# A change to a kernel

A Trainium2 kernel in raw Bass. Each change is traced through the code before it is run; then its result is given, and at the end why.

## The inputs

The reference program's inputs, by name, type and shape:

~~~text
x: float32 [2, 1024, 2048]
ctx_4096: float32 [2, 2048, 2048]
g_xattn: float32 [1]
g_ffn: float32 [1]
L0_xattn_x1_scale: float32 [1]
L0_xattn_x1_zp: float32 [1]
L0_xattn_x2_scale: float32 [1]
L0_xattn_x2_zp: float32 [1]
L0_ffn_route_w: float32 [8, 2048]
L0_ffn_A: float32 [8, 16, 2048]
L0_ffn_Bw: float32 [8, 2048, 16]
~~~

## The kernel

This version passes the check below. Parts that the changes do not touch are left out, as marked.

~~~python
from contextlib import ExitStack
import numpy as np
import concourse.bass as bass
from concourse import mybir
P = 128
B, M, D = 2, 1024, 2048
CTX = 2048
E, R = 8, 16
ER = E * R
TB = M // P
T = B * TB
KC = D // P
NW = 512
NB = D // NW
PIECES = 4
PK = KC // PIECES
WC = ER + E
GK = KC // 4
# ... lines 19 to 22 left out
TINY = 1e-30
G = 4
# ... lines 25 to 35 stand in the diff
def build(nc, x, ctx, g_x, g_f, x1_scale, x1_zp, x2_scale, x2_zp, route_w, A, Bw, out):
    f32, bf16, f16 = mybir.dt.float32, mybir.dt.bfloat16, mybir.dt.float16
# ... lines 38 to 47 left out
    with st:
# ... lines 49 to 52 left out
        def sem(name):
            return st.enter_context(nc.semaphore(name))
        s_x_loaded = [sem("x_loaded0"), sem("x_loaded1"), sem("x_loaded2"), sem("x_loaded3")]
# ... lines 56 to 59 left out
        s_b_loaded = sem("b_loaded")
        s_stored = [sem("stored0"), sem("stored1"), sem("stored2"), sem("stored3")]
# ... lines 62 to 64 left out
        s_idf_made = sem("idf_made")
# ... lines 66 to 68 left out
        s_eid_ready = sem("eid_ready")
# ... lines 70 to 80 left out
        s_cd_done = sem("cd_done")
        s_kdd_done = sem("kdd_done")
# ... lines 83 to 90 stand in the diff
        s_r_high = sem("r_high")
        s_a_low = sem("a_low")
        s_r_low = sem("r_low")
        s_b_permuted = sem("b_permuted")
        s_b_turned = sem("b_turned")
        s_b_raw = sem("b_raw")
# ... lines 97 to 105 left out
        s_bn1_done = sem("bn1_done")
        s_stats1 = sem("stats1")
# ... lines 108 to 111 left out
        s_affine1 = sem("affine1")
        s_q1_ready = sem("q1_ready")
# ... lines 114 to 120 stand in the diff
        s_bn2_done = sem("bn2_done")
        s_stats2 = sem("stats2")
# ... lines 123 to 126 left out
        s_y_ready = sem("y_ready")
        s_y_turned = sem("y_turned")
        s_y_high = sem("y_high")
        s_y_split = sem("y_split")
        s_yhi_made = sem("yhi_made")
        s_yf_made = sem("yf_made")
        s_ylo_made = sem("ylo_made")
        s_yhiT_loaded = sem("yhiT_loaded")
        s_yloT_loaded = sem("yloT_loaded")
# ... lines 136 to 162 left out
        c8 = sb("c8", [P, 3, PIECES, PK * NW], i8)
# ... lines 164 to 170 left out
        WT = sb("WT", [P, KC, 2 * WC], f16)
# ... lines 172 to 186 left out
        idf = sb("idf", [P, P], f32)
# ... lines 188 to 192 left out
        diag = pick
        diag8 = sb("diag8", [E, E], f32)
# ... lines 195 to 208 left out
        bn1 = sb("bn1", [P, 2, NB, 6], f32)
        bn2 = sb("bn2", [P, G, NB, 6], f32)
        mv1 = sb("mv1", [P, T, 2], f32)
# ... lines 212 to 219 left out
        wmax = sb("wmax", [P, 3], f32)
        rmax = sb("rmax", [E, 3], f32)
# ... lines 222 to 225 left out
        turn = [bank("turn0"), bank("turn1")]
        turnb = [t[:, :].bitcast(bf16) for t in turn]
        hp = bank("hp")
        wp = bank("wp")
# ... lines 230 to 232 left out
        a_nat = b_nat = c8f[1]
        b_raw = b_nat
        r_nat, b_perm = xs[0:E, 4, :], xs[:, 4, :]
        ynq = yn[:, :, :].rearrange("p a n -> p (a n)").bitcast(bf16)
        early = [yT[:, :, :, :].rearrange("p a k m -> p (a k m)").bitcast(f32), y[:, :], stage[:, 0, :], stage[:, 1, :]]
        def xcol(t, c0, c1):
            return xs[:, HOME[t], c0:c1] if HOME[t] < 5 else c8f[HOME[t] - 5][:, c0:c1]
        def q1T(t):
            if t in (2, 3):
                return ynq[:, (t - 2) * D:(t - 1) * D].rearrange("p (k m) -> p k m", k=KC)
            return qa[:, t % 2, :, :]
# ... lines 244 to 253 left out
        def in_q2(piece):
            nb, q = piece // PIECES % NB, piece % PIECES
# ... lines 256 to 262 stand in the diff
                return s_b_raw, 3 + b
            return s_y_split, 4 * YP[t] + 3 + b
        block_ = st.enter_context(nc.Block())
        @block_.sync
        def _(sp):
            def load_x(t):
                sp.dma_start(xcol(t, 0, D), x_t[t]).then_inc(s_x_loaded[t % 4], 16)
            def load_ctx(piece):
                b, nb, q = piece // EARLY, piece // PIECES % NB, piece % PIECES
                emptied = piece - 4 if piece < EARLY + 2 else piece - 2
                if piece in (EARLY, EARLY + 1):
                    emptied = piece - 2
                if emptied >= 0:
                    sp.wait_ge(s_ctx_affine, emptied + 1)
                sp.dma_start(place(piece).rearrange("p (c n) -> p c n", c=PK),
                             ctx_k[b, :, q * PK:(q + 1) * PK, nb * NW:(nb + 1) * NW]).then_inc(landed(piece)[0], 16)
            def load_x_after(t, gone):
                sp.wait_ge(s_stored[gone % 4], 16 * (gone // 4 + 1))
                load_x(t)
            def store(t):
# ... lines 283 to 297 stand in the diff
            load_ctx(0)
            load_ctx(1)
            load_ctx(2)
# ... lines 301 to 312 left out
            sp.wait_ge(s_a_turned, 4)
            sp.dma_start(b_nat.rearrange("p (e j r) -> p e (j r)", e=E, r=R),
                         B_v.rearrange("p e j r -> p e (j r)")).then_inc(s_b_loaded, 16)
            load_ctx(16)
            load_ctx(17)
# ... lines 318 to 341 stand in the diff
                        sp.wait_ge(s_ctx_ready, EARLY + 2 * (nb + 1))
                        sp.wait_ge(s_ctx_ready_act, 2 * (nb + 1))
                        load_x(t + 2)
# ... lines 345 to 360 stand in the diff
                sp.wait_ge(s_outp_read, NB * (T - 1) + 2 * (half + 1))
                sp.dma_start(out_t[T - 1][:, half * D // 2:(half + 1) * D // 2],
                             xcol(T - 1, half * D // 2, (half + 1) * D // 2)).then_inc(s_half_stored, 16)
# ... lines 364 to 367 left out
        def _(pool):
# ... lines 369 to 407 left out
            def widen_ctx(piece):
                if piece >= EARLY:
                    pool.wait_ge(s_main_done, UNIT[TB - 1, piece // PIECES % NB] + 1)
                pool.wait_ge(s_ctx_affine, piece + 1)
                pool.tensor_copy(in_q2(piece), c8_of(piece)).then_inc(s_ctx_ready, 1)
            def widen_x(t):
                pool.wait_ge(s_affine1, t + 1)
                pool.wait_ge(s_q1_seen, t)
                if t <= QD:
                    pool.wait_ge(s_q1T_turned, 2 * t)
                else:
# ... lines 419 to 436 stand in the diff
            second_norm(2)
            second_norm(3)
            first_norm(5)
# ... lines 440 to 461 left out
        def _(act):
# ... lines 463 to 466 left out
            def affine_ctx(piece):
                act.wait_ge(landed(piece)[0], landed(piece)[1])
                if 4 <= piece < EARLY + PIECES:
                    act.wait_ge(s_ctx_ready, piece - 3)
# ... lines 471 to 477 stand in the diff
                   .then_inc(s_ctx_affine, 1)
            def widen_ctx(piece):
                act.wait_ge(s_main_done, UNIT[TB - 1, piece // PIECES % NB] + 1)
                act.wait_ge(s_ctx_affine, piece + 1)
                act.activation(in_q2(piece), c8_of(piece), ACT.Copy).then_inc(s_ctx_ready_act, 1)
            def affine_x(t):
                act.wait_ge(s_norm1, t + 1)
                if t:
# ... lines 486 to 504 stand in the diff
                    act.wait_ge(s_y_turned, 4 * t)
                act.activation(y[:, :], xcol(t, 0, D), ACT.Identity, bias=sc2[:, t, 2:3], scale=sc2[:, t, 1:2])\
                   .then_inc(s_y_ready, 1)
            def norm_group(g):
# ... lines 509 to 515 stand in the diff
                act.wait_ge(s_y_turned, 4 * YP[t] + g + 1)
                if g == 0 and t:
                    act.wait_ge(s_h_done, t)
                act.activation(yT[:, 0, GK * g:GK * (g + 1), :].rearrange("p k m -> p (k m)"), turn[g % 2][:, :],
# ... lines 520 to 534 stand in the diff
                act.wait_ge(s_h_done, t + 1)
                act.activation(hs[:, :], hp[:, WC:2 * WC], ACT.Copy).then_inc(s_hs_done, 1)
            def take_wh(t):
                act.wait_ge(s_wh_turned, t + 1)
                act.activation(whT[:, :, :].rearrange("p a m -> p (a m)"), wph[:, 0:2 * P], ACT.Copy)\
                   .then_inc(s_whT_ready, 1)
# ... lines 541 to 545 left out
            affine_x(1)
            affine_ctx(2)
            affine_ctx(3)
            affine_x(2)
# ... lines 550 to 643 stand in the diff
                    widen_ctx(EARLY + 2 * PIECES + 2)
                    widen_ctx(EARLY + 2 * PIECES + 3)
            take_h(T - 2)
# ... lines 647 to 653 left out
            high_part(T - 1, 2)
            high_part(T - 1, 3)
            take_h(T - 1)
# ... lines 657 to 662 stand in the diff
            dve.reciprocal(inv[:, :], par[:, 0:2]).then_inc(s_inv_done, 1)
            dve.tensor_scalar(zpc[:, :], par[:, 2:4], ZC, None, ALU.subtract).then_inc(s_zpc_ready, 1)
            dve.tensor_scalar(dz[:, :], par[:, 2:4], -1.0, ZC, ALU.mult, ALU.add).then_inc(s_dz_done, 1)
            dve.tensor_scalar(nz[:, :], par[:, 2:4], ZC, None, ALU.not_equal).then_inc(s_nz_done, 1)
            dve.wait_ge(s_inv_done, 1)
# ... lines 668 to 680 stand in the diff
            dve.tensor_tensor(cc[:, :], c12[:, 0:1], th[:, 0:1], ALU.mult).then_inc(s_cc_done, 1)
            dve.wait_ge(s_cc_done, 1)
            dve.wait_ge(s_dz_done, 1)
            dve.tensor_scalar(cd[:, :], dz[:, :], cc[:, :], None, ALU.mult).then_inc(s_cd_done, 1)
# ... lines 685 to 695 left out
            def take_q1T(t):
                for half in range(2):
                    dve.wait_ge(s_q1T_turned, 2 * t + half + 1)
                    dve.tensor_copy(q1T(t)[:, half * KC // 2:(half + 1) * KC // 2, :].rearrange("p k m -> p (k m)"),
                                    turnb[half]).then_inc(s_q1T_dve, 1)
            def scale_of(dst, src, step):
                dve.tensor_reduce(dst[:, 0:1], src, AX.X, ALU.max, apply_absolute_value=True).then_inc(step, 1)
                dve.wait_ge(step, 1)
                dve.tensor_scalar(dst[:, 1:2], dst[:, 0:1], 1.0 / WS, TINY, ALU.mult, ALU.max).then_inc(step, 1)
# ... lines 705 to 715 stand in the diff
                dve.tensor_scalar(wsc[:, 1:2], bmax[:, 1:2], wsc[:, 0:1], None, ALU.mult).then_inc(s_wsc_step, 1)
                dve.tensor_scalar(rsc[:, :], rmax[:, 1:2], 1.0 / YS, None, ALU.mult).then_inc(s_wsc_step, 1)
                dve.wait_ge(s_wsc_step, 3)
                dve.tensor_scalar(diag[:, :], idf[:, :], wsc[:, 1:2], None, ALU.mult).then_inc(s_diag_ready, 1)
# ... lines 720 to 727 left out
            def see_q1(t):
                with dve.If(other_zp != 0):
                    row_sums(t)
                    dve.sem_inc(s_passed, 1)
                    dve.nop()
                dve.sem_inc(s_q1_seen, 1)
# ... lines 734 to 746 left out
            def tile_terms(t):
                with dve.If(other_zp != 0):
                    row_sums(t)
                    for nb in range(NB):
                        add_terms(t, nb)
                    dve.sem_inc(s_passed, 1)
                    dve.nop()
                dve.sem_inc(s_q1_seen, 1)
            def add_main(t, nb):
                c0, c1 = nb * NW, (nb + 1) * NW
                n = UNIT[t, nb]
                dve.wait_ge(s_main_done, n + 1)
                dve.scalar_tensor_tensor(out=xcol(t, c0, c1), in0=mainp[n % 2][:, :], scalar=cc[:, :],
                                         in1=xcol(t, c0, c1), op0=ALU.mult, op1=ALU.add).then_inc(s_main_added, 1)
                dve.wait_ge(s_main_added, n + 1)
                dve.bn_stats(bn2[:, t % G, nb, :], xcol(t, c0, c1)).then_inc(s_bn2_done, 1)
            def stats2_sum(t):
                dve.wait_ge(s_bn2_done, UNIT[t, NB - 1] + 1)
                dve.bn_aggr(mv2[:, t, :], bn2[:, t % G, :, :].rearrange("p a b -> p (a b)")).then_inc(s_stats2, 1)
            def low_part(t, g):
                dve.wait_ge(s_y_high, 4 * YP[t] + g + 1)
                span = slice(GK * g, GK * (g + 1))
# ... lines 769 to 777 stand in the diff
                dve.wait_ge(s_hs_done, n)
                dve.tensor_tensor(hl[:, :], hp[:, 0:WC], hs[:, :], ALU.add).then_inc(s_h_read, 1)
                dve.wait_ge(s_h_read, n)
                dve.tensor_tensor(hl[:, :], hl[:, :], wscale[:, :], ALU.mult).then_inc(s_hl_done, 1)
# ... lines 782 to 804 left out
                dve.scalar_tensor_tensor(out=whs[:, 1, :], in0=wh[:, :], scalar=am[:, 2:3], in1=whs[:, 0, :],
                                         op0=ALU.mult, op1=ALU.subtract).then_inc(s_wh_ready, 1)
                dve.wait_ge(s_tsc_done, n)
            def add_experts(t, g):
                dve.wait_ge(s_out_done, NB * t + g + 1)
# ... lines 810 to 823 stand in the diff
            widen_x(2)
            see_q1(2)
            take_q1T(2)
# ... lines 827 to 879 stand in the diff
            dve.wait_ge(s_scales_spread, 1)
# ... lines 881 to 942 stand in the diff
                gate(t - 2)
                add_main(t, 0)
                low_rows(t - 1)
                add_main(t, 1)
                add_experts(t - 2, 0)
                add_experts(t - 2, 1)
                add_main(t, 2)
                add_experts(t - 2, 2)
# ... lines 951 to 956 stand in the diff
            add_experts(T - 2, 1)
            add_experts(T - 2, 2)
            add_experts(T - 2, 3)
# ... lines 960 to 965 left out
        def _(pe):
# ... lines 967 to 978 left out
            def turn_q1(t):
                pe.wait_ge(s_q1_ready, t + 1)
                for half in range(2):
                    wait_turn("q", t, half)
                    for k in range(KC // 2):
                        c = half * KC // 2 + k
                        last = pe.transpose(turnb[half][:, k * P:(k + 1) * P], q1[:, c * P:(c + 1) * P], idb[:, :])
# ... lines 986 to 1006 stand in the diff
                if c == 0:
# ... lines 1008 to 1012 left out
                for j in range(4):
                    last = pe.transpose(turn[c % 2][:, j * P:(j + 1) * P], bj[:, 4 * c + j], idf[:, :])
# ... lines 1015 to 1027 left out
            def column_sums(t, blocks):
                with pe.If(other_zp != 0):
                    for nb in blocks:
# ... lines 1031 to 1034 left out
                        for k in range(KC):
                            last = pe.matmul(wp[:, :], onesb[:, :], q2[:, nb, k, :], start=(k == 0), stop=(k == KC - 1))
# ... lines 1037 to 1040 left out
            def unit(t, nb, between):
                n = UNIT[t, nb]
# ... lines 1043 to 1052 stand in the diff
                    pe.wait_ge(s_main_added, n - 1)
                for run in range(4):
                    if t in (0, TB):
                        wait_piece(t // TB, nb, run)
                    for k in range(4 * run, 4 * run + 4):
                        last = pe.matmul(mainp[n % 2][:, :], q1T(t)[:, k, :], q2[:, nb, k, :],
                                         start=(k == 0), stop=(k == KC - 1))
                    if run == 3:
# ... lines 1061 to 1071 stand in the diff
                    pe.wait_ge(s_y_split, 4 * YP[t] + g - 1)
                for k in range(GK):
                    c = GK * g + k
                    last = pe.transpose(turn[g % 2][:, k * P:(k + 1) * P], y[:, c * P:(c + 1) * P], idf[:, :])
# ... lines 1076 to 1082 left out
            def h_group(t, g):
                if g == 0 and t:
                    pe.wait_ge(s_h_read, t)
                pe.wait_ge(s_y_split, 4 * YP[t] + g + 1)
                for c in range(GK * g, GK * (g + 1)):
                    h_high(c)
                    last = h_low(c)
                if g == 3:
# ... lines 1091 to 1100 stand in the diff
            def turn_wh(t):
                pe.wait_ge(s_wh_ready, t + 1)
                for part in range(2):
                    last = pe.transpose(wph[:, part * P:(part + 1) * P], whs[:, part, :], idh[:, :])
                last.then_inc(s_wh_turned, 1)
            def expert_product(t, g):
# ... lines 1107 to 1117 left out
            def plain(run):
# ... lines 1119 to 1122 left out
            def in_10(run):
                if run == 2:
                    turn_q1(2)
            def in_21(run):
# ... lines 1127 to 1220 stand in the diff
            unit(4, 2, in_42)
            unit(4, 3, in_43)
            column_sums(5, range(NB))
# ... lines 1224 to 1230 stand in the diff
                        turn_wh(t - 2)
                    if run == 3:
                        expert_product(t - 2, 0)
                def unit2(run):
                    if run in (1, 3):
                        expert_product(t - 2, (run + 1) // 2)
# ... lines 1237 to 1251 stand in the diff
                expert_product(T - 2, g)
            turn_y(T - 1, 0)
            turn_y(T - 1, 1)
# ... lines 1255 to 1278 left out
~~~

## The check

Each version is built for the chip and then run in the instruction-level simulator with its race detector on. The run must end, and the outputs must be finite and agree with the reference within bounds. A version can fail by a data race, a semaphore race, a deadlock, NaN or inf, wrong values, a read of memory that it has not written, or a refusal by the build. The simulator fills memory that was never written with NaN and refuses most reads of bytes that still belong to an earlier tile.

## Change 1, to the kernel above

~~~diff
--- before.py
+++ after.py
@@ -25,11 +25,12 @@
 RAMP = [(0, 0), (1, 0), (2, 0), (0, 1), (1, 1), (2, 1), (3, 0), (3, 1),
         (0, 2), (1, 2), (2, 2), (3, 2), (0, 3), (1, 3), (2, 3), (3, 3)]
 UNIT = {u: i for i, u in enumerate(RAMP + [(t, nb) for t in range(G, T) for nb in range(NB)])}
-QD = G + 1
-YP = {0: 0, 1: 1, 2: 2, 3: 3, T - 1: 4}
-TURNS = [("q", 0), ("q", 1), ("q", 2), ("q", 3), ("a", 0), ("b", 0), ("q", 4), ("y", 0), ("y", 1), ("y", 2), ("y", 3),
-         ("y", T - 1)]
-HOME = [7, 0, 1, 2, 3, 4, 0, 1, 2, 3, 4, 6, 7, 0, 1, 2]
+QD = TB + 1
+YD = 6
+YP = {0: 0, 1: 1, 2: 2, 3: 3, 4: 4, 5: 5, T - 1: YD}
+TURNS = [("q", 0), ("q", 1), ("q", 2), ("q", 3), ("a", 0), ("b", 0), ("q", 4), ("y", 0), ("y", 1), ("y", 2), ("q", 5),
+         ("y", 3), ("y", 4), ("q", 6), ("y", 5), ("q", 7), ("q", 8), ("y", T - 1)]
+HOME = [0, 7, 1, 2, 3, 4, 0, 1, 2, 3, 4, 6, 7, 0, 1, 2]
 EARLY = NB * PIECES
 LATE = EARLY + 3 * PIECES
 PIECE_COUNT = B * EARLY
@@ -83,8 +84,8 @@
         s_wmax_step = sem("wmax_step")
         s_rmax_step = sem("rmax_step")
         s_bmax_step = sem("bmax_step")
-        s_a_scale = sem("a_scale")
-        s_r_scale = sem("r_scale")
+        s_a_scaled = sem("a_scaled")
+        s_r_scaled = sem("r_scaled")
         s_a_turned = sem("a_turned")
         s_r_turned = sem("r_turned")
         s_a_high = sem("a_high")
@@ -114,7 +115,6 @@
         s_q1_seen = sem("q1_seen")
         s_q1T_turned = sem("q1T_turned")
         s_q1T_dve = sem("q1T_dve")
-        s_q1T_act = sem("q1T_act")
         s_q1T_loaded = sem("q1T_loaded")
         s_main_done = sem("main_done")
         s_main_added = sem("main_added")
@@ -256,7 +256,7 @@
             return q2[:, nb, q * PK:(q + 1) * PK, :].rearrange("p k n -> p (k n)")
         def turn_free(kind, t, b):
             if kind == "q":
-                return (s_q1T_dve, 2 * t + b + 1) if t < 3 else (s_q1T_act, 2 * (t - 3) + b + 1)
+                return s_q1T_dve, 2 * t + b + 1
             if kind == "a":
                 return s_a_low, 3 + b
             if kind == "b":
@@ -283,15 +283,15 @@
                 sp.wait_ge(s_outp_read, NB * (t + 1))
                 sp.dma_start(out_t[t], xcol(t, 0, D)).then_inc(s_stored[t % 4], 16)
             def flip_q1(t):
-                sp.wait_ge(s_main_done, UNIT[(1 if t == QD else t - 2), NB - 1] + 1)
+                sp.wait_ge(s_main_done, UNIT[t - 2, NB - 1] + 1)
                 sp.wait_ge(s_q1_ready, t + 1)
                 sp.dma_start_transpose(q1T(t), q1[:, :]).then_inc(s_q1T_loaded, 16)
             def flip_high(t):
                 sp.wait_ge(s_h_done, t)
-                sp.wait_ge(s_yhi_made, t - G + 1)
+                sp.wait_ge(s_yhi_made, t - YD + 1)
                 sp.dma_start_transpose(yT[:, 0, :, :], yn[:, 0, :]).then_inc(s_yhiT_loaded, 16)
             def flip_low(t):
-                sp.wait_ge(s_ylo_made, t - G + 1)
+                sp.wait_ge(s_ylo_made, t - YD + 1)
                 sp.dma_start_transpose(yT[:, 1, :, :], yn[:, 1, :]).then_inc(s_yloT_loaded, 16)
             load_x(0)
             load_x(1)
@@ -318,24 +318,24 @@
             sp.wait_ge(s_b_turned, 4)
             load_x(5)
             load_ctx(18)
-            flip_q1(5)
             load_ctx(19)
             store(0)
+            load_x_after(6, 0)
             load_ctx(20)
+            store(1)
             load_ctx(21)
-            store(1)
-            load_x_after(6, 1)
-            flip_high(4)
-            load_ctx(22)
             store(2)
             load_x_after(7, 2)
-            flip_low(4)
+            load_ctx(22)
             load_ctx(23)
-            flip_q1(6)
+            store(3)
+            load_x_after(8, 3)
             load_ctx(24)
-            store(3)
-            late = {6: (25, 26, 27), 7: (28, 29, 30, 31)}
-            for t in range(6, T):
+            load_ctx(25)
+            load_ctx(26)
+            load_ctx(27)
+            store(4)
+            for t in range(7, T):
                 if t + 2 < T:
                     if HOME[t + 2] >= 5:
                         nb = HOME[t + 2] - 5
@@ -345,16 +345,14 @@
                     else:
                         load_x_after(t + 2, [u for u in range(t) if HOME[u] == HOME[t + 2]][-1])
                 flip_high(t - 1)
-                pieces = late.get(t, ())
-                for piece in pieces[0:1]:
-                    load_ctx(piece)
+                if t == TB - 1:
+                    load_ctx(LATE)
                 flip_low(t - 1)
-                for piece in pieces[1:2]:
-                    load_ctx(piece)
-                if t + 1 < T:
+                if t == TB - 1:
+                    for piece in range(LATE + 1, LATE + 4):
+                        load_ctx(piece)
+                if t + 1 in range(QD, T):
                     flip_q1(t + 1)
-                for piece in pieces[2:]:
-                    load_ctx(piece)
                 store(t - 2)
             store(T - 2)
             for half in range(2):
@@ -419,18 +417,17 @@
                     pool.wait_ge(s_q1T_loaded, 16 * (t - QD))
                 pool.tensor_copy(q1[:, :], x8[:, :]).then_inc(s_q1_ready, 1)
             first_norm(0)
+            first_norm(1)
             widen_ctx(0)
-            first_norm(1)
             widen_ctx(1)
             widen_ctx(2)
             first_norm(2)
             for piece in range(3, 8):
                 widen_ctx(piece)
             first_norm(3)
-            for piece in range(8, 15):
+            for piece in range(8, 16):
                 widen_ctx(piece)
             first_norm(4)
-            widen_ctx(15)
             second_norm(0)
             widen_x(4)
             second_norm(1)
@@ -471,7 +468,7 @@
                 if piece == EARLY + PIECES:
                     act.wait_ge(s_weights_ready, 1)
                 if piece == EARLY + 2 * PIECES:
-                    act.wait_ge(s_stored[0], 16)
+                    act.wait_ge(s_stored[1], 16)
                 if piece == LATE:
                     act.wait_ge(s_ctx_ready, EARLY + 2)
                 act.activation(c8_of(piece), place(piece), ACT.Identity, bias=zpc[:, 1:2], scale=inv[:, 1:2])\
@@ -486,19 +483,6 @@
                     act.wait_ge(s_q1_ready, t)
                 act.activation(x8[:, :], xcol(t, 0, D), ACT.Identity, bias=sc1[:, t, 2:3], scale=sc1[:, t, 1:2])\
                    .then_inc(s_affine1, 1)
-            def take_q1T(t):
-                for half in range(2):
-                    act.wait_ge(s_q1T_turned, 2 * t + half + 1)
-                    act.activation(q1T(t)[:, half * KC // 2:(half + 1) * KC // 2, :].rearrange("p k m -> p (k m)"),
-                                   turnb[half], ACT.Copy).then_inc(s_q1T_act, 1)
-            def a_high(c):
-                act.wait_ge(s_a_turned, c + 1)
-                act.activation(WT[:, GK * c:GK * (c + 1), 0:ER], turn[c % 2][:, :].rearrange("p (k m) -> p k m", k=GK),
-                               ACT.Copy).then_inc(s_a_high, 1)
-            def take_b(c):
-                act.wait_ge(s_b_turned, c + 1)
-                act.activation(b_raw.rearrange("e (p j) -> e j p", j=KC)[:, 4 * c:4 * c + 4, :],
-                               turn[c % 2][:, :].rearrange("e (j p) -> e j p", j=4), ACT.Copy).then_inc(s_b_raw, 1)
             def norm_rows(t):
                 act.wait_ge(s_norm2, t + 1)
                 if t:
@@ -509,7 +493,7 @@
                 c0, c1 = g * GK * P, (g + 1) * GK * P
                 if g == 0:
                     act.wait_ge(s_norm2, T)
-                    act.wait_ge(s_ylo_made, T - 1 - G)
+                    act.wait_ge(s_ylo_made, T - 1 - YD)
                 act.activation(y[:, c0:c1], xcol(T - 1, c0, c1), ACT.Identity, bias=sc2[:, T - 1, 2:3],
                                scale=sc2[:, T - 1, 1:2]).then_inc(s_y_ready, 1)
             def high_part(t, g):
@@ -520,15 +504,15 @@
                                ACT.Copy).then_inc(s_y_high, 1)
             def norm_split(t):
                 act.wait_ge(s_norm2, t + 1)
-                if t == G:
+                if t == YD:
                     act.wait_ge(s_main_done, UNIT[G - 1, NB - 1] + 1)
-                    act.wait_ge(s_y_turned, 4 * G)
+                    act.wait_ge(s_y_turned, 4 * YD)
                 else:
-                    act.wait_ge(s_yhiT_loaded, 16 * (t - G))
+                    act.wait_ge(s_yhiT_loaded, 16 * (t - YD))
                 act.activation(yn[:, 0, :], xcol(t, 0, D), ACT.Identity, bias=sc2[:, t, 2:3], scale=sc2[:, t, 1:2])\
                    .then_inc(s_yhi_made, 1)
-                if t > G:
-                    act.wait_ge(s_ylo_made, t - G)
+                if t > YD:
+                    act.wait_ge(s_ylo_made, t - YD)
                 act.activation(y[:, :], xcol(t, 0, D), ACT.Identity, bias=sc2[:, t, 2:3], scale=sc2[:, t, 1:2])\
                    .then_inc(s_yf_made, 1)
             def take_h(t):
@@ -550,94 +534,84 @@
             for piece in range(4, 9):
                 affine_ctx(piece)
             affine_x(3)
-            affine_ctx(9)
-            affine_ctx(10)
-            take_q1T(3)
-            affine_ctx(11)
-            affine_ctx(12)
-            a_high(0)
-            a_high(1)
-            affine_ctx(13)
-            a_high(2)
-            a_high(3)
+            for piece in range(9, 16):
+                affine_ctx(piece)
+            act.wait_ge(s_b_loaded, 16)
             act.wait_ge(s_r_turned, 1)
-            act.activation(WT[:, :, ER:WC], wp[:, 0:KC * E].rearrange("p (k m) -> p k m", k=KC),
-                           ACT.Copy).then_inc(s_r_high, 1)
-            affine_ctx(14)
-            affine_ctx(15)
-            act.wait_ge(s_b_loaded, 16)
             act.activation(b_perm.rearrange("p (j e r) -> p e j r", e=E, r=R),
                            b_nat.rearrange("p (e j r) -> p e j r", e=E, r=R), ACT.Copy).then_inc(s_b_permuted, 1)
-            take_b(0)
             affine_x(4)
-            take_b(1)
-            take_b(2)
-            take_b(3)
             norm_rows(0)
+            affine_ctx(16)
             act.wait_ge(s_consts, 4)
             act.wait_ge(s_bmax_step, 3)
             act.activation(BT[:, 0, :], b_raw, ACT.Identity, bias=zero[:, :], scale=bmax[:, 2:3]).then_inc(s_b_high, 1)
-            act.wait_ge(s_main_done, UNIT[0, NB - 1] + 1)
-            take_q1T(4)
             for g in range(4):
                 high_part(0, g)
             norm_rows(1)
-            affine_ctx(16)
             take_h(0)
+            affine_ctx(17)
             high_part(1, 0)
             high_part(1, 1)
-            affine_x(5)
             high_part(1, 2)
+            take_wh(0)
             high_part(1, 3)
             norm_rows(2)
-            affine_ctx(17)
-            take_wh(0)
             take_h(1)
-            affine_ctx(18)
+            affine_x(5)
             high_part(2, 0)
             high_part(2, 1)
-            affine_ctx(19)
+            affine_ctx(18)
             high_part(2, 2)
+            take_wh(1)
             high_part(2, 3)
             norm_rows(3)
             take_h(2)
-            take_wh(1)
-            affine_ctx(20)
+            affine_ctx(19)
             high_part(3, 0)
             high_part(3, 1)
+            take_wh(2)
             high_part(3, 2)
+            high_part(3, 3)
+            norm_rows(4)
+            take_h(3)
+            affine_x(6)
+            affine_ctx(20)
+            high_part(4, 0)
+            take_wh(3)
+            high_part(4, 1)
+            high_part(4, 2)
+            high_part(4, 3)
             affine_ctx(21)
-            high_part(3, 3)
-            take_wh(2)
-            take_h(3)
-            norm_split(4)
             affine_ctx(22)
-            take_wh(3)
-            affine_x(6)
             affine_ctx(23)
+            take_h(4)
+            norm_rows(5)
             affine_ctx(24)
-            for t in range(6, T):
+            affine_x(7)
+            take_wh(4)
+            for g in range(4):
+                high_part(5, g)
+            affine_ctx(25)
+            affine_ctx(26)
+            for t in range(7, T):
                 take_h(t - 2)
                 if t == TB:
                     widen_ctx(LATE + 2)
                     widen_ctx(LATE + 3)
                 norm_split(t - 1)
                 if t == TB - 1:
+                    affine_ctx(27)
                     widen_ctx(EARLY + 2)
                     widen_ctx(EARLY + 3)
                 if t + 1 < T:
                     affine_x(t + 1)
-                if t == 6:
-                    affine_ctx(25)
                 if t == TB - 1:
                     affine_ctx(LATE)
                     affine_ctx(LATE + 1)
                     widen_ctx(EARLY + PIECES + 2)
                     widen_ctx(EARLY + PIECES + 3)
                 take_wh(t - 2)
-                if t == 6:
-                    affine_ctx(26)
-                    affine_ctx(27)
                 if t == TB - 1:
                     affine_ctx(LATE + 2)
                     affine_ctx(LATE + 3)
@@ -657,6 +631,13 @@
             take_wh(T - 1)
         @block_.vector
         def _(dve):
+            def stats1(t):
+                dve.wait_ge(s_x_loaded[t % 4], 16 * (t // 4 + 1))
+                for nb in range(NB):
+                    dve.bn_stats(bn1[:, t % 2, nb, :], xcol(t, nb * NW, (nb + 1) * NW)).then_inc(s_bn1_done, 1)
+                dve.wait_ge(s_bn1_done, NB * (t + 1))
+                dve.bn_aggr(mv1[:, t, :], bn1[:, t % 2, :, :].rearrange("p a b -> p (a b)")).then_inc(s_stats1, 1)
+            stats1(0)
             dve.wait_ge(s_par_spread, 1)
             dve.tensor_copy(par[:, 0:6], outp[0][:, 0:6]).then_inc(s_par_copied, 1)
             dve.wait_ge(s_par_copied, 1)
@@ -668,13 +649,7 @@
             dve.tensor_scalar(ninv[:, :], inv[:, 0:1], -1.0, None, ALU.mult).then_inc(s_par_ready, 1)
             dve.wait_ge(s_nz_done, 1)
             dve.tensor_tensor(flag[:, :], nz[:, 0:1], nz[:, 1:2], ALU.add).then_inc(s_flag_ready, 1)
-            def stats1(t):
-                dve.wait_ge(s_x_loaded[t % 4], 16 * (t // 4 + 1))
-                for nb in range(NB):
-                    dve.bn_stats(bn1[:, t % 2, nb, :], xcol(t, nb * NW, (nb + 1) * NW)).then_inc(s_bn1_done, 1)
-                dve.wait_ge(s_bn1_done, NB * (t + 1))
-                dve.bn_aggr(mv1[:, t, :], bn1[:, t % 2, :, :].rearrange("p a b -> p (a b)")).then_inc(s_stats1, 1)
-            stats1(0)
+            stats1(1)
             dve.wait_ge(s_tanh_done, 1)
             dve.tensor_tensor(c12[:, 0:1], par[:, 0:1], par[:, 1:2], ALU.mult).then_inc(s_s12_done, 1)
             dve.wait_ge(s_s12_done, 1)
@@ -705,11 +680,23 @@
                 dve.wait_ge(step, 2)
                 dve.reciprocal(dst[:, 2:3], dst[:, 1:2]).then_inc(step, 1)
                 dve.wait_ge(step, 3)
-            def a_low(c):
+            def take_a(c):
+                dve.wait_ge(s_a_turned, c + 1)
+                at_c = turn[c % 2][:, :].rearrange("p (k m) -> p k m", k=GK)
+                high = WT[:, GK * c:GK * (c + 1), 0:ER]
+                dve.tensor_copy(high, at_c).then_inc(s_a_high, 1)
                 dve.wait_ge(s_a_high, c + 1)
-                dve.tensor_tensor(WT[:, GK * c:GK * (c + 1), WC:WC + ER],
-                                  turn[c % 2][:, :].rearrange("p (k m) -> p k m", k=GK),
-                                  WT[:, GK * c:GK * (c + 1), 0:ER], ALU.subtract).then_inc(s_a_low, 1)
+                dve.tensor_tensor(WT[:, GK * c:GK * (c + 1), WC:WC + ER], at_c, high, ALU.subtract).then_inc(s_a_low, 1)
+            def take_router():
+                dve.wait_ge(s_r_turned, 1)
+                at_r = wp[:, 0:KC * E].rearrange("p (k m) -> p k m", k=KC)
+                dve.tensor_copy(WT[:, :, ER:WC], at_r).then_inc(s_r_high, 1)
+                dve.wait_ge(s_r_high, 1)
+                dve.tensor_tensor(WT[:, :, WC + ER:2 * WC], at_r, WT[:, :, ER:WC], ALU.subtract).then_inc(s_r_low, 1)
+            def take_b(c):
+                dve.wait_ge(s_b_turned, c + 1)
+                dve.tensor_copy(b_raw.rearrange("e (p j) -> e j p", j=KC)[:, 4 * c:4 * c + 4, :],
+                                turn[c % 2][:, :].rearrange("e (j p) -> e j p", j=4)).then_inc(s_b_raw, 1)
             def spread_scales():
                 dve.tensor_scalar(wsc[:, 0:1], wmax[:, 1:2], 1.0 / YS, None, ALU.mult).then_inc(s_wsc_step, 1)
                 dve.wait_ge(s_wsc_step, 1)
@@ -769,9 +756,9 @@
                 dve.tensor_tensor(yT[:, 1, span, :].rearrange("p k m -> p (k m)"), turn[g % 2][:, :],
                                   yT[:, 0, span, :].rearrange("p k m -> p (k m)"), ALU.subtract).then_inc(s_y_split, 1)
             def low_rows(t):
-                dve.wait_ge(s_yf_made, t - G + 1)
-                if t > G:
-                    dve.wait_ge(s_yloT_loaded, 16 * (t - G))
+                dve.wait_ge(s_yf_made, t - YD + 1)
+                if t > YD:
+                    dve.wait_ge(s_yloT_loaded, 16 * (t - YD))
                 dve.tensor_tensor(yn[:, 1, :], y[:, :], yn[:, 0, :], ALU.subtract).then_inc(s_ylo_made, 1)
             def gate(t):
                 n = t + 1
@@ -810,14 +797,13 @@
                 dve.scalar_tensor_tensor(out=xcol(t, g * NW, (g + 1) * NW), in0=outp[g % 2][:, :],
                                          scalar=tsc[:, t:t + 1], in1=xcol(t, g * NW, (g + 1) * NW),
                                          op0=ALU.mult, op1=ALU.add).then_inc(s_outp_read, 1)
-            stats1(1)
             widen_x(0)
+            see_q1(0)
             take_q1T(0)
-            see_q1(0)
             widen_x(1)
             see_q1(1)
+            stats1(2)
             unit_terms(0, 0)
-            stats1(2)
             take_q1T(1)
             add_main(0, 0)
             unit_terms(1, 0)
@@ -827,53 +813,55 @@
             add_main(1, 0)
             unit_terms(2, 0)
             add_main(2, 0)
+            stats1(3)
             unit_terms(0, 1)
             add_main(0, 1)
-            stats1(3)
             unit_terms(1, 1)
             add_main(1, 1)
             unit_terms(2, 1)
             widen_x(3)
             see_q1(3)
+            take_q1T(3)
             add_main(2, 1)
             unit_terms(3, 0)
             add_main(3, 0)
             unit_terms(3, 1)
             dve.wait_ge(s_a_loaded, 16)
             scale_of(wmax, a_nat, s_wmax_step)
-            dve.wait_ge(s_idf_made, 1)
-            dve.wait_ge(s_eid_ready, 1)
-            dve.tensor_scalar(diag[:, :], idf[:, :], wmax[:, 2:3], None, ALU.mult).then_inc(s_a_scale, 1)
+            dve.tensor_scalar(a_nat, a_nat, wmax[:, 2:3], None, ALU.mult).then_inc(s_a_scaled, 1)
             add_main(3, 1)
             unit_terms(0, 2)
             dve.wait_ge(s_r_loaded, 16)
             scale_of(rmax, r_nat, s_rmax_step)
-            dve.tensor_scalar(diag8[:, :], idf[0:E, 0:E], rmax[:, 2:3], None, ALU.mult).then_inc(s_r_scale, 1)
+            dve.tensor_scalar(r_nat, r_nat, rmax[:, 2:3], None, ALU.mult).then_inc(s_r_scaled, 1)
             add_main(0, 2)
             unit_terms(1, 2)
-            a_low(0)
-            a_low(1)
+            for c in range(4):
+                take_a(c)
             add_main(1, 2)
             unit_terms(2, 2)
-            a_low(2)
-            a_low(3)
+            take_router()
             add_main(2, 2)
-            dve.wait_ge(s_r_high, 1)
-            dve.tensor_tensor(WT[:, :, WC + ER:2 * WC], wp[:, 0:KC * E].rearrange("p (k m) -> p k m", k=KC),
-                              WT[:, :, ER:WC], ALU.subtract).then_inc(s_r_low, 1)
             unit_terms(3, 2)
             add_main(3, 2)
+            stats1(4)
             unit_terms(0, 3)
-            stats1(4)
             add_main(0, 3)
             stats2_sum(0)
+            take_b(0)
             unit_terms(1, 3)
+            take_b(1)
             add_main(1, 3)
             stats2_sum(1)
+            take_b(2)
             unit_terms(2, 3)
+            take_b(3)
             dve.wait_ge(s_b_raw, 4)
             scale_of(bmax, b_raw, s_bmax_step)
+            dve.wait_ge(s_idf_made, 1)
+            dve.wait_ge(s_eid_ready, 1)
             spread_scales()
+            take_q1T(4)
             add_main(2, 3)
             stats2_sum(2)
             unit_terms(3, 3)
@@ -881,62 +869,84 @@
             dve.tensor_copy(wscale[:, :], outp[0][:, 0:WC]).then_inc(s_wscale_ready, 1)
             low_part(0, 0)
             low_part(0, 1)
+            low_part(0, 2)
             add_main(3, 3)
             stats2_sum(3)
+            low_part(0, 3)
             dve.wait_ge(s_b_high, 1)
             dve.scalar_tensor_tensor(out=BT[:, 1, :], in0=b_raw, scalar=bmax[:, 2:3], in1=BT[:, 0, :],
                                      op0=ALU.mult, op1=ALU.subtract).then_inc(s_weights_ready, 1)
             dve.wait_ge(s_wscale_ready, 1)
             tile_terms(4)
-            low_part(0, 2)
-            low_part(0, 3)
             gate(0)
-            add_main(4, 0)
             low_part(1, 0)
             low_part(1, 1)
-            stats1(5)
+            add_main(4, 0)
             low_part(1, 2)
             low_part(1, 3)
+            stats1(5)
             add_main(4, 1)
             add_experts(0, 0)
             gate(1)
+            add_experts(0, 1)
             low_part(2, 0)
-            add_experts(0, 1)
+            add_experts(0, 2)
             low_part(2, 1)
-            add_experts(0, 2)
+            add_experts(0, 3)
             low_part(2, 2)
-            add_experts(0, 3)
+            add_main(4, 2)
             low_part(2, 3)
-            add_main(4, 2)
+            take_q1T(5)
+            add_experts(1, 0)
             gate(2)
-            add_experts(1, 0)
-            low_part(3, 0)
             add_experts(1, 1)
-            low_part(3, 1)
-            add_experts(1, 2)
-            low_part(3, 2)
-            add_experts(1, 3)
             add_main(4, 3)
             stats2_sum(4)
             tile_terms(5)
+            add_experts(1, 2)
+            low_part(3, 0)
+            add_experts(1, 3)
+            low_part(3, 1)
+            low_part(3, 2)
             low_part(3, 3)
             add_experts(2, 0)
+            add_main(5, 0)
+            add_experts(2, 1)
+            stats1(6)
             gate(3)
-            add_experts(2, 1)
             add_experts(2, 2)
-            add_main(5, 0)
             add_experts(2, 3)
-            low_rows(4)
             add_main(5, 1)
+            low_part(4, 0)
+            low_part(4, 1)
             add_experts(3, 0)
+            low_part(4, 2)
             add_experts(3, 1)
-            stats1(6)
+            low_part(4, 3)
+            add_main(5, 2)
             add_experts(3, 2)
             add_experts(3, 3)
-            add_main(5, 2)
+            take_q1T(6)
             add_main(5, 3)
             stats2_sum(5)
-            for t in range(6, T):
+            tile_terms(6)
+            gate(4)
+            stats1(7)
+            add_main(6, 0)
+            low_part(5, 0)
+            low_part(5, 1)
+            add_main(6, 1)
+            add_experts(4, 0)
+            low_part(5, 2)
+            low_part(5, 3)
+            add_experts(4, 1)
+            add_main(6, 2)
+            add_experts(4, 2)
+            add_experts(4, 3)
+            take_q1T(7)
+            add_main(6, 3)
+            stats2_sum(6)
+            for t in range(7, T):
                 tile_terms(t)
                 if t + 1 < T:
                     stats1(t + 1)
@@ -951,6 +961,8 @@
                 add_experts(t - 2, 3)
                 if t == T - 1:
                     gate(T - 2)
+                if t + 1 < QD:
+                    take_q1T(t + 1)
                 add_main(t, 3)
                 stats2_sum(t)
             add_experts(T - 2, 0)
@@ -986,21 +998,19 @@
                     last.then_inc(s_q1T_turned, 1)
             def turn_a(c):
                 if c == 0:
-                    pe.wait_ge(s_a_scale, 1)
+                    pe.wait_ge(s_a_scaled, 1)
                 if c < 2:
                     wait_turn("a", 0, c)
                 else:
                     pe.wait_ge(s_a_low, c - 1)
                 for k in range(GK):
-                    last = pe.matmul(turn[c % 2][:, k * P:(k + 1) * P],
-                                     a_nat[:, (GK * c + k) * P:(GK * c + k + 1) * P], diag[:, :],
-                                     start=True, stop=True)
+                    last = pe.transpose(turn[c % 2][:, k * P:(k + 1) * P],
+                                        a_nat[:, (GK * c + k) * P:(GK * c + k + 1) * P], idf[:, :])
                 last.then_inc(s_a_turned, 1)
             def turn_router():
-                pe.wait_ge(s_r_scale, 1)
+                pe.wait_ge(s_r_scaled, 1)
                 for k in range(KC):
-                    last = pe.matmul(wp[:, k * E:(k + 1) * E], r_nat[:, k * P:(k + 1) * P], diag8[:, :],
-                                     start=True, stop=True)
+                    last = pe.transpose(wp[:, k * E:(k + 1) * E], r_nat[:, k * P:(k + 1) * P], idf[0:E, 0:E])
                 last.then_inc(s_r_turned, 1)
             def turn_b(c):
                 bj = b_perm.rearrange("p (j m) -> p j m", m=ER)
@@ -1043,10 +1053,8 @@
                 if t < G:
                     column_sums(t, (nb,))
                 if nb == 0:
-                    if t < 3:
+                    if t < QD:
                         pe.wait_ge(s_q1T_dve, 2 * (t + 1))
-                    elif t < QD:
-                        pe.wait_ge(s_q1T_act, 2 * (t - 2))
                     else:
                         pe.wait_ge(s_q1T_loaded, 16 * (t - QD + 1))
                 if n >= 2:
@@ -1061,11 +1069,11 @@
                         last.then_inc(s_main_done, 1)
                     between(run)
             def turn_y(t, g):
-                if t < G:
+                if t < YD:
                     if g == 0:
                         pe.wait_ge(s_y_ready, t + 1)
                 else:
-                    pe.wait_ge(s_y_ready, G + g + 1)
+                    pe.wait_ge(s_y_ready, YD + g + 1)
                 if g < 2:
                     wait_turn("y", t, g)
                 else:
@@ -1091,10 +1099,10 @@
                     last.then_inc(s_h_done, 1)
             def h_rows(t):
                 pe.wait_ge(s_h_read, t)
-                pe.wait_ge(s_yhiT_loaded, 16 * (t - G + 1))
+                pe.wait_ge(s_yhiT_loaded, 16 * (t - YD + 1))
                 for c in range(KC):
                     h_high(c)
-                pe.wait_ge(s_yloT_loaded, 16 * (t - G + 1))
+                pe.wait_ge(s_yloT_loaded, 16 * (t - YD + 1))
                 for c in range(KC):
                     last = h_low(c)
                 last.then_inc(s_h_done, 1)
@@ -1127,94 +1135,112 @@
                 if run == 2:
                     turn_q1(3)
             def in_12(run):
-                if run != 2:
-                    turn_a(min(run, 2))
+                turn_a(run)
             def in_22(run):
                 if run == 1:
-                    turn_a(3)
-                if run == 3:
                     turn_router()
             def in_03(run):
-                if run == 2:
+                if run == 3:
                     turn_b(0)
             def in_13(run):
-                if run in (0, 2):
+                if run in (1, 3):
                     turn_b(1 + run // 2)
             def in_23(run):
-                if run == 0:
+                if run == 1:
                     turn_b(3)
-                if run == 3:
+                if run == 2:
                     turn_q1(4)
             def in_33(run):
                 if run == 0:
                     spread_scales()
-                if run in (1, 2):
-                    turn_y(0, run - 1)
+                turn_y(0, run)
+                if run >= 2:
+                    h_group(0, run - 2)
             ramp = {(0, 0): in_00, (1, 0): in_10, (2, 1): in_21, (1, 2): in_12, (2, 2): in_22, (0, 3): in_03,
                     (1, 3): in_13, (2, 3): in_23, (3, 3): in_33}
             turn_q1(0)
             for t, nb in RAMP:
                 unit(t, nb, ramp.get((t, nb), plain))
             def in_40(run):
-                if run == 0:
-                    turn_y(0, 2)
-                    turn_y(0, 3)
-                    h_group(0, 0)
+                if run < 2:
+                    h_group(0, run + 2)
+                else:
+                    turn_y(1, run - 2)
+                if run == 3:
+                    h_group(1, 0)
+            def in_41(run):
                 if run == 1:
-                    h_group(0, 1)
-                    h_group(0, 2)
-                    h_group(0, 3)
-                if run >= 2:
-                    turn_y(1, run - 2)
-            def in_41(run):
+                    turn_wh(0)
                 if run < 2:
                     turn_y(1, run + 2)
-                if run >= 1:
-                    h_group(1, run - 1)
-                if run == 2:
-                    turn_wh(0)
+                if run >= 2:
+                    expert_product(0, run - 2)
+                if run < 3:
+                    h_group(1, run + 1)
+            def in_42(run):
+                if run < 2:
+                    expert_product(0, run + 2)
                 if run == 3:
-                    h_group(1, 3)
-                    expert_product(0, 0)
-            def in_42(run):
-                if run < 3:
-                    expert_product(0, run + 1)
+                    turn_wh(1)
                 turn_y(2, run)
                 if run >= 2:
                     h_group(2, run - 2)
             def in_43(run):
                 if run == 0:
-                    h_group(2, 2)
-                    h_group(2, 3)
-                    turn_wh(1)
-                if run >= 1:
-                    turn_y(3, run - 1)
+                    turn_q1(5)
+                else:
                     expert_product(1, run - 1)
+                if run < 2:
+                    h_group(2, run + 2)
                 if run == 3:
-                    expert_product(1, 3)
+                    turn_y(3, 0)
             def in_50(run):
                 if run == 0:
-                    turn_y(3, 3)
-                    h_group(3, 0)
+                    expert_product(1, 3)
+                if run == 1:
                     turn_wh(2)
-                if run == 1:
-                    h_group(3, 1)
-                    h_group(3, 2)
-                    expert_product(2, 0)
-                if run == 2:
-                    h_group(3, 3)
+                if run < 3:
+                    turn_y(3, run + 1)
+                if run >= 1:
+                    h_group(3, run - 1)
                 if run >= 2:
-                    expert_product(2, run - 1)
+                    expert_product(2, run - 2)
             def in_51(run):
                 if run == 0:
-                    expert_product(2, 3)
+                    h_group(3, 3)
+                if run < 2:
+                    expert_product(2, run + 2)
+                if run == 3:
+                    turn_y(4, 0)
+            def in_52(run):
+                if run == 0:
+                    turn_wh(3)
+                else:
+                    expert_product(3, run - 1)
+                if run < 3:
+                    turn_y(4, run + 1)
+            def in_53(run):
+                if run == 0:
+                    expert_product(3, 3)
+                if run == 3:
+                    turn_q1(6)
+            def in_61(run):
+                if run == 1:
+                    turn_wh(4)
+                if run == 3:
+                    expert_product(4, 0)
+                if run >= 1:
+                    turn_y(5, run - 1)
+            def in_62(run):
+                if run == 0:
+                    turn_y(5, 3)
+                if run in (1, 3):
+                    expert_product(4, (run + 1) // 2)
+            def in_63(run):
+                if run == 1:
+                    expert_product(4, 3)
                 if run == 2:
-                    turn_wh(3)
-                if run == 3:
-                    expert_product(3, 0)
-            def in_52(run):
-                if run < 3:
-                    expert_product(3, run + 1)
+                    turn_q1(7)
             column_sums(4, range(NB))
             unit(4, 0, in_40)
             unit(4, 1, in_41)
@@ -1224,7 +1250,14 @@
             unit(5, 0, in_50)
             unit(5, 1, in_51)
             unit(5, 2, in_52)
-            unit(5, 3, plain)
+            unit(5, 3, in_53)
+            for g in range(4):
+                h_group(4, g)
+            column_sums(6, range(NB))
+            unit(6, 0, plain)
+            unit(6, 1, in_61)
+            unit(6, 2, in_62)
+            unit(6, 3, in_63)
             def slot(t):
                 def unit1(run):
                     if run == 1:
@@ -1237,15 +1270,21 @@
                 def unit3(run):
                     if run == 1:
                         expert_product(t - 2, 3)
+                    if run == 2 and t + 1 < QD:
+                        turn_q1(t + 1)
                     if run == 2 and t == T - 1:
                         h_rows(T - 2)
+                if t - 2 < YD:
+                    for g in range(4):
+                        h_group(t - 2, g)
+                else:
+                    h_rows(t - 2)
                 column_sums(t, range(NB))
-                h_rows(t - 2)
                 unit(t, 0, plain)
                 unit(t, 1, unit1)
                 unit(t, 2, unit2)
                 unit(t, 3, unit3)
-            for t in range(6, T):
+            for t in range(7, T):
                 slot(t)
             turn_wh(T - 2)
             for g in range(4):
~~~

### Trace

1. The diff, in order.
- `QD` becomes 9, `YD = 6` is new, and `YP`, `TURNS` and `HOME` change. Tile 0 moves to xs slot 0, tile 1 to c8f[2], tile 2 to xs slot 1.
- Semaphores: a_scaled and r_scaled are renames; s_q1T_act goes. `turn_free("q")` uses only s_q1T_dve.
- SP: flips use YD, and ctx loads, stores and x loads are reordered.
- Pool: first_norm(1), first_norm(4) and widen_ctx(15) move.
- ACT: take_q1T, a_high and take_b go. norm_rows runs for tiles 0..5, and norm_split starts at 6. Piece 24 waits s_stored[1].
- DVE: stats1(0) moves up. take_a, take_router, take_b and take_q1T(3..8) run here. a_nat and r_nat are scaled in place.
- PE: A and router turns become transposes through idf. Tiles 4 and 5 go through turn_y and h_group, and q1 tiles 5..8 through turn_q1.

2. Do the homes collide? Tile 6 (slot 0) follows tile 0: `load_x_after(6, 0)` waits s_stored[0] >= 16. Tile 7 (slot 1) follows tile 2, and tile 8 (slot 2) follows tile 3: s_stored[3] >= 16. At t=7, tile 9 (slot 3) finds u=4, whose store was just issued. Tile 5 takes slot 4 after s_b_turned >= 4. Piece 24 lands in c8f[2], held by tile 1, and waits s_stored[1] >= 16. Each reuse has its matching wait.

3. Does TURNS match PE issue order? PE runs q0, q1, q2, q3, a, b, q4 (2,3), y0 (3,3), y1, y2 (4,2), q5 (4,3) run 0, y3, y4 (5,1)/(5,2), q6 (5,3), y5 (6,1)/(6,2), q7 (6,3), q8 in slot 7, yT-1. The list is the same. Thresholds: q5 after y2 needs y_split 11 and 12, which are low_part(2,2) and (2,3). DVE issues both before take_q1T(5). q6 after y4 needs 19 and 20, low_part(4,2) and (4,3), before take_q1T(6). The last y uses YP 6, so 4*6 prior increments match six tiles.

4. Can take_q1T overwrite a live q1T? q1T(4) uses qa[0], last read by unit(0,3). The explicit ACT wait is gone, but DVE has run add_main(0,3), which waits s_main_done. Tile 5 follows add_main(1,3), tile 6 follows add_main(4,3), tile 7 follows (5,3), and tile 8 follows (6,3). `flip_q1(9)` waits UNIT[7,3]+1 before qa[1]. Pool widen_x(9) needs q1T_turned 18, and widen_x(10) needs q1T_loaded 16. The counts fit.

5. Are the A, R and B chains ordered? `scale_of` waits step 3. The in-place multiply increments s_a_scaled, and turn_a(0) waits on it. The B load over a_nat waits s_a_turned 4. DVE take_a reads turn[c % 2], increments a_high, waits for it, then subtracts; turn_a(2) waits a_low 1. r_nat is read by PE before s_r_turned, which ACT awaits before writing b_perm. take_b writes b_raw only after s_b_turned. The deciding wait in turn_b, on b_permuted, is left out, but that part is unchanged. In these chains all PSUM-to-f16 work is on VectorE, and the transposes are fp32 into an fp32 bank, as turn_y does.

6. Is idf ordered before PE reads it? turn_a formerly read diag, behind the DVE wait on s_idf_made; now it reads idf directly, and that DVE wait stands later. The PE preamble and the maker of idf are left out. PE has waited on ctx_ready, q1_ready and the identity idb by (1,2), any of which may carry the order. This stays open and cannot be settled on the printed lines.

7. Does wp collide? turn_router waits only s_r_scaled and moves from run 3 to run 1 of (2,2). unit_terms(2,2) reads the column sums. In the earlier version run 3 also had no printed wait behind unit_terms(2,2), because turn_a(3) needs only a_low 2. The guard must be in the unprinted column_sums lines, which hold at run 1 as well. DVE finishes all four take_a before unit_terms(2,2), and PE issued all four turn_a in (1,2), so no cycle forms.

8. Does the middle deadlock? In (1,3), turn_b(2) needs b_raw 1, from take_b(0) issued before unit_terms(1,3). turn_q1(4) needs q1_ready 5: affine_x(4) follows b_permuted, and widen_x(4) needs second_norm(0) after stats2_sum(0). All of these precede take_q1T(4). In (3,3), turn_y(0,2) needs split 1; ACT reaches high_part(0,0) after affine_ctx(16) and bmax_step 3, both available. In (4,1), h_group(1,2) needs low_part(1,2), whose high part precedes take_wh(0). In (4,3) run 3, expert_product(1,2) needs add_experts(1,0), which follows take_q1T(5); the turn comes at run 0.

9. Tiles 5 and 6. take_q1T(6) precedes add_main(5,3). turn_q1(6) needs widen_x(6), hence stats1(6), issued after add_main(5,0), and affine_x(6) after norm_rows(4). The Pool order there is left out. ACT affine_ctx(24) needs SP past store(3), i.e. outp_read 16, which is add_experts(3,3), before take_q1T(6). low_part(5,0) needs affine_x(7), from stats1(7) placed before add_main(6,0). take_wh(4) needs turn_wh(4) at (6,1) run 1, behind gate(4). Progress holds.

10. Transition to flips. norm_split(6) waits y_turned 24 and UNIT[3,3], freeing y and the q1T halves in yn. flip_high(6) waits h_done 6, given by h_group(5) in slot 7, and yhi_made 1. flip_low(6) waits ylo_made 1. h_rows(6) in slot 8 waits 16. SP load_ctx(29) needs 28 affines; affine_ctx(27) comes after norm_split(6), and flip_high(6) was issued earlier. turn_q1(8) at run 2 of (7,3) needs widen_x(8), whose Pool place is unseen.

11. Does whT survive? Each turn_wh(t) follows the last expert_product(t-1) on PE: (1,3) in (5,0) run 0 before turn_wh(2) at run 1; (3,3) in (5,3) before turn_wh(4). The Trainium skill states that matmuls complete in program order, so this closes.

12. Weighing: no printed line gives a fault. The riskiest new access is PE reading idf in turn_a, with its order resting on unprinted lines; next is the Pool order around widen_x(6) and widen_x(8). The reworked counts, homes and turn chain agree throughout, closed for the turn banks by `return s_q1T_dve, 2 * t + b + 1` and the matching TURNS. The forecast is a pass.

Verdict before the run: it passes the check (chance of passing: 71 in 100).

### Result

The version passed the check. It also gave the right result on a Trainium2 chip.

## Why change 1 passed

A near version failed with a data race:

~~~text
RaceCondition: Single-core race (core 0)
READ(c8) without proper synchronization with prior op WRITE(c8) which is DVE instruction #99, but this READ is only synchronized with DVE instructions through #97.
Prior Instruction I-1419 : DVE TensorCopy wait:S[b_turned]>=3 out=[dt.float32@c8_set+2056:[[6144, 128], [1, 4], [16, 128]]] in=[dt.float32@turn0_set:[[512, 128], [1, 512]]]  update:S[b_raw]++1
Current Instruction I-1433 : DVE TensorReduce out=[dt.float32@bmax_set:[[3, 128], [1, 1]]] in=[dt.float32@c8_set+2048:[[6144, 128], [1, 2048]]] op=AluOpType.max axis=AxisListType.X apply_absolute_value=True  update:S[bmax_step]++1
~~~

From that version to this one:

~~~diff
--- before.py
+++ after.py
@@ -857,4 +857,5 @@
             unit_terms(2, 3)
             take_b(3)
+            dve.wait_ge(s_b_raw, 4)
             scale_of(bmax, b_raw, s_bmax_step)
             dve.wait_ge(s_idf_made, 1)
~~~

The easiest place to break is the B scale on VectorE. `take_b` moved there from ScalarE, so the four copies into `b_raw` and the reduction `scale_of(bmax, b_raw, s_bmax_step)` now share one engine. `dve.wait_ge(s_b_raw, 4)` looks redundant, but it keeps the result right: each copy does `.then_inc(s_b_raw, 1)`, so 4 means that all four have written.

The near version lacks that wait. Its message names `I-1419`, waiting `b_turned>=3` and writing c8 from 2056. That is `take_b(2)`: 2048 plus 4*2. The reader `I-1433` takes 2048 elements from 2048 and is synchronized with DVE instructions only through #97, while the write is #99. The waits inside `scale_of` come after that reduction, so they do not guard it.

The deciding rule is in the Trainium skill's VectorE page: the pipeline drain does not make a same-engine read-after-write safe; a semaphore wait does. The message applies the same rule. In the passing kernel before the change, this wait already stood before `scale_of`, ordering ScalarE's copies against VectorE's read.

This version passed in the simulator and gave the right result on the chip. The near version was not run on a chip.

The trace in hindsight. The forecast was right. Step 5 came nearest to deciding it, but said only "take_b writes b_raw only after s_b_turned"; it never named `dve.wait_ge(s_b_raw, 4)`, so the risk that the near version shows was not closed. The pass rested on the counts in steps 2 to 4 and 8 to 11, which recount correctly.

Step 1 is false in listing under the `HOME` changes "tile 2 to xs slot 1": `HOME[2]` is 1 before and after. Only tiles 0 and 1 change home.

Steps 6, 7 and 9, the end of step 10, and the `turn_b` and `expert_product` thresholds in step 8 rested on left-out lines. The result settles the open doubts about `idf` and the Pool order for this program.

To carry over. When copies move onto the engine that already reads their result, check that a completion wait covering the last copy still stands before the first read; on VectorE, program order does not replace it.
